# A change to a kernel

A Trainium2 kernel in raw Bass. Each change is traced through the code before it is run; then its result is given, and at the end why.

## The inputs

The reference program's inputs, by name, type and shape:

~~~text
L0_attn_x: float32 [4, 512, 512]
L0_attn_Wq: float32 [512, 16, 32]
L0_attn_bq: float32 [16, 32]
L0_attn_Wk: float32 [512, 16, 1]
L0_attn_bk: float32 [16, 1]
L0_attn_Wv: float32 [512, 16, 1]
L0_attn_bv: float32 [16, 1]
L0_ffn_weight: float32 [512, 512]
L0_ffn_bias: float32 [512]
L0_ffn_centroids: float32 [64, 512]
L0_ffn_assignments: int32 [512]
L0_c: float32 [4, 512]
L0_wmod: float32 [512, 3072]
L1_attn_w_q: float32 [512, 4096]
L1_attn_w_k: float32 [512, 1024]
L1_attn_w_v: float32 [512, 1024]
L1_attn_w_o: float32 [4096, 512]
L1_ffn_gate_wq: int32 [1792, 512]
L1_ffn_gate_scale: float32 [1792]
L1_ffn_up_wq: int32 [1792, 512]
L1_ffn_up_scale: float32 [1792]
L1_ffn_down_wq: int32 [512, 1792]
L1_ffn_down_scale: float32 [512]
L1_c: float32 [4, 512]
L1_wmod: float32 [512, 3072]
~~~

## The kernel

This version passes the check below. Parts that the changes do not touch are left out, as marked.

~~~python
from contextlib import ExitStack
import concourse.bass as bass
from concourse import mybir
ALU = mybir.AluOpType
ACT = mybir.ActivationFunctionType
AX = mybir.AxisListType
F32 = mybir.dt.float32
F32R = mybir.dt.float32r
BF16 = mybir.dt.bfloat16
I32 = mybir.dt.int32
P = 128
EPS = 1e-5
# ... lines 13 to 16 left out
MOD_SA, MOD_CA, MOD_GA, MOD_SB, MOD_CB, MOD_GB = range(6)
def adaln_two_blocks(nc, x, Wq, bq, Wk, bk, Wv, bv, ffn_w, ffn_b, cent, assign, c0, wmod0,
                     w_q, w_k, w_v, w_o, gate_wq, gate_s, up_wq, up_s, down_wq, down_s, c1, wmod1, out):
    B, S, D = x.shape
# ... lines 21 to 23 left out
    NM = 6 * D // P
    E0, H0 = Wq.shape[1], Wq.shape[2]
# ... lines 26 to 32 left out
    QSCALE = float(HD) ** -0.5
    PAIR = 2
    assert D == 512 and S == 512 and E0 * H0 == D and GQ * HD == D and F % P == 0
# ... lines 36 to 42 left out
    with ctx:
# ... lines 44 to 50 left out
        ps = ctx.enter_context(nc.psum_tensor("ps", [P, 8, 512], F32))
# ... lines 52 to 61 left out
        def mods_finish(link, layer, turned_mods, first, end, tmp):
            m = mod[layer]
            span = slice(DC * first, DC * end)
            link(nc.vector.tensor_copy(m[:, span, :], turned_mods.rearrange("p (n b) -> p n b", b=B)[:, span, :]))
            for which in range(first, end):
                v = m[:, DC * which:DC * which + DC, :]
                if which in (MOD_CA, MOD_CB):
                    link(nc.vector.tensor_scalar(v, v, 1.0, None, ALU.add))
                if which in (MOD_GA, MOD_GB):
                    link(nc.vector.tensor_scalar(tmp[:, 0], v, 0.0, 2.0, ALU.is_ge, ALU.mult))
                    link(nc.vector.tensor_scalar(tmp[:, 0], tmp[:, 0], 1.0, None, ALU.subtract))
                    link(nc.vector.scalar_tensor_tensor(tmp[:, 1], v, -1.0, v, ALU.mult, ALU.max))
                    link(nc.vector.scalar_tensor_tensor(v, tmp[:, 1], GATE_MIN, tmp[:, 0], ALU.max, ALU.mult))
# ... lines 75 to 92 left out
        def modulate(dst, bank, layer, scale, shift, c, b):
            return nc.scalar.activation(dst, ps[:, bank, :], ACT.Identity,
                                        bias=mod[layer][:, DC * shift + c, b:b + 1],
                                        scale=mod[layer][:, DC * scale + c, b:b + 1])
# ... lines 97 to 130 left out
        with l0:
# ... lines 132 to 140 left out
            rows_full, rows_copied, mods_ps = (sem(n) for n in ("rows_full", "rows_copied", "mods_ps"))
            cT = sb(l0, "cT", [P, 2, DC, B], F32)
            mrow = sb(l0, "mrow", [B, 2, D], F32)
            tmp_g = sb(l0, "tmp_g", [P, 2, DC, B], F32)
# ... lines 145 to 152 left out
            def copy_mod(act, m, banks):
                act.wait_ge(rows_full, m + 1)
                if m >= 2:
                    act.wait_ge(mods_ps, m - 1)
                nc.scalar.activation(mrow[:, m % 2, :], ps[0:B, banks + m % 2, :], ACT.Copy).then_inc(rows_copied, 1)
            def turn_mod(pe, m, turned):
# ... lines 159 to 162 left out
                last.then_inc(mods_ps, 1)
            a = ExitStack()
            with a:
# ... lines 166 to 169 left out
                wcat = sb(a, "wcat", [P, DC, 3 * E0], F32)
                bq_in = sb(a, "bq_in", [P, D], F32)
                bcat = sb(a, "bcat", [P, 3 * E0], F32)
# ... lines 173 to 177 left out
                qkv = sb(a, "qkv", [P, TB, 3 * E0], F32)
                sc = sb(a, "sc", [P, TB, E0 * E0], F32)
                ex = sb(a, "ex", [P, TB, E0 * E0], F32)
                red = sb(a, "red", [P, 4, TB * E0], F32)
# ... lines 182 to 185 left out
                mods_done, chain = sem("mods_done"), sem("chain")
                var_done, std_done, xh_done, turned, hT_done = (sem(n) for n in ("var", "std", "xh", "turned", "hT"))
                projected, logits, ex_done, upd_done, wcat_done = (sem(n) for n in ("projected", "logits", "ex", "upd", "wcat"))
# ... lines 189 to 191 left out
                o_t = sb(a, "o_t", [P, 2, TB * E0], F32)
                LAST_VECTOR = TB // 2
                def gated(t, b):
                    by_head = lambda v: v.rearrange("p (d h) -> p d h", h=H0)
                    o = o_t[:, b % 2, t * E0:(t + 1) * E0].rearrange("p (d o) -> p d o", o=1).to_broadcast([P, E0, H0])
                    return by_head(upd[:, t, :]), by_head(gates_sb[:]), o
                BANK_R, BANK_T, BANK_P, BANK_G = 0, 2, 6, 7
                turned_mods = [ps[:, BANK_P, TB * 3 * E0 + k * NM * B:TB * 3 * E0 + (k + 1) * NM * B] for k in range(2)]
                at_c = TB * 3 * E0 + 2 * NM * B
                turned_c = ps[:, BANK_P, at_c:at_c + 2 * DC * B]
                MODS_BEHIND = {0: range(3, 5), 1: range(5, 7), 2: range(7, 8), 3: ()}
                with nc.Block() as block:
                    @block.sync
                    def _(sp):
# ... lines 206 to 213 left out
                        sp.dma_start(wcat[:, :, E0:2 * E0], Wk.rearrange("(c p) e o -> p c (e o)", p=P)).then_inc(ld_w, 16)
                        sp.dma_start(wcat[:, :, 2 * E0:3 * E0], Wv.rearrange("(c p) e o -> p c (e o)", p=P)).then_inc(ld_w, 16)
                        sp.dma_start(bq_in[:], bq.rearrange("(o e) h -> o (e h)", o=1).to_broadcast([P, D])).then_inc(ld_b, 16)
                        sp.dma_start(bcat[:, E0:2 * E0], bk.rearrange("e o -> o e").to_broadcast([P, E0])).then_inc(ld_b, 16)
                        sp.dma_start(bcat[:, 2 * E0:3 * E0], bv.rearrange("e o -> o e").to_broadcast([P, E0])).then_inc(ld_b, 16)
                        for b in range(1, B):
                            sp.dma_start(X[:, b * TB:(b + 1) * TB, :], x_t[b]).then_inc(ld_x[b], 16)
                            if b < 3:
                                load_wm(wm0[:, :, 2 * D * b:2 * D * (b + 1)], wmod0, b, ld_wm[b])
                        for k in range(3):
                            load_wm(wm1_b[:] if k == 0 else wm1_a[:, :, 2 * D * (k - 1):2 * D * k], wmod1, k, ld_wm[3 + k])
                        sp.dma_start(cen_in[:], cent).then_inc(ld_ffn, 16)
                        sp.dma_start(w_in[:], ffn_w.rearrange("(c p) i -> p c i", p=P)).then_inc(ld_ffn, 16)
                        sp.dma_start(bias_r[:], ffn_b.rearrange("(o d) -> o d", o=1).to_broadcast([P, D])).then_inc(ld_ffn, 16)
                        sp.dma_start(asg[:], assign.rearrange("(o d) -> o d", o=1).to_broadcast([NCL, D])).then_inc(ld_ffn, 16)
                        load_kv(sp, 0)
                        sp.wait_ge(ld_ffn, 64)
                        sp.wait_ge(kv_in, 32)
                    @block.gpsimd
                    def _(pool):
                        nc.gpsimd.memset(ident[:], 0.0).then_inc(consts, 1)
                        pool.wait_ge(consts, 1)
                        nc.gpsimd.affine_select(out=ident[:], in_=ident[:], compare_op=ALU.not_equal, fill=1.0,
                                                base=0, pattern=[[-1, P]], channel_multiplier=1).then_inc(consts, 1)
                        pool.wait_ge(consts, 2)
                        nc.gpsimd.tensor_copy(ident_b[:], ident[:]).then_inc(consts, 1)
                        for b in range(B):
                            pool.wait_ge(o_done, b + 1)
                            pool.wait_ge(gates_copied, b + 1)
                            tiles = range(LAST_VECTOR if b == B - 1 else 0, TB)
                            for t in tiles:
                                last = nc.gpsimd.tensor_tensor(*gated(t, b), ALU.mult)
                            last.then_inc(upd_done, 1)
                            pool.wait_ge(upd_done, b + 1)
                            for t in tiles:
                                x_ = X[:, b * TB + t, :]
                                last = nc.gpsimd.tensor_tensor(x_, x_, upd[:, t, :], ALU.add)
                            last.then_inc(x1_done, 1)
                    @block.scalar
                    def _(act):
                        act.wait_ge(ld_c, 32)
                        nc.scalar.activation(c_in[:], c_in[:], ACT.Silu).then_inc(silu_done, 1)
                        act.wait_ge(ct_turned, 1)
                        nc.scalar.activation(cT[:], turned_c.rearrange("p (l c b) -> p l c b", l=2, b=B), ACT.Copy).then_inc(ct_copied, 1)
                        def root(b):
                            act.wait_ge(var_done, b + 1)
                            nc.scalar.activation(std[:], mv[:, :, 1], ACT.Sqrt).then_inc(std_done, 1)
                        def transposed(b):
                            if b == 0:
                                act.wait_ge(mods_done, 1)
                            else:
                                act.wait_ge(projected, b)
                            for c in range(DC):
                                act.wait_ge(turned, DC * b + c + 1)
                                modulate(hT[:, c, :], BANK_T + c, 0, MOD_CA, MOD_SA, c, b).then_inc(hT_done, 1)
                        def copy_rows(m):
                            copy_mod(act, m, BANK_R)
                        root(0)
                        copy_rows(0)
                        copy_rows(1)
                        root(1)
                        transposed(0)
                        copy_rows(2)
# ... lines 277 to 288 stand in the diff
                                copy_rows(m)
                    @block.vector
                    def _(dve):
                        n_chain = [0]
                        def link(ins):
                            n_chain[0] += 1
                            ins.then_inc(chain, 1)
                            dve.wait_ge(chain, n_chain[0])
                        def statistics(b):
                            dve.wait_ge(ld_x[b], 16)
                            if b >= 1:
                                dve.wait_ge(xh_done, b)
                            tile_stats(link, X[:, b * TB:(b + 1) * TB, :], stats, mv).then_inc(var_done, 1)
                        def normal(b):
                            dve.wait_ge(std_done, b + 1)
                            if b >= 1:
                                dve.wait_ge(turned, DC * b)
                            normalise(link, X[:, b * TB:(b + 1) * TB, :], mv, std, xh).then_inc(xh_done, 1)
                        statistics(0)
                        normal(0)
                        dve.wait_ge(ld_w, 48)
                        for c in range(DC):
                            last = nc.vector.tensor_reduce(wcat[:, c, 0:E0], wq_in[:, c, :].rearrange(
                                "p (e h) -> p e h", h=H0), AX.X, ALU.add)
                        last.then_inc(wcat_done, 1)
                        dve.wait_ge(ld_b, 48)
                        link(nc.vector.tensor_reduce(bcat[:, 0:E0], bq_in[:].rearrange("p (e h) -> p e h", h=H0),
                                                     AX.X, ALU.add))
                        statistics(1)
                        normal(1)
                        dve.wait_ge(mods_ps, 2)
# ... lines 320 to 329 stand in the diff
                                                         .to_broadcast([P, TB, 3 * E0]), ALU.add))
                            s4 = sc[:].rearrange("p t (d e) -> p t d e", e=E0)
                            row = lambda k: qkv[:, :, k * E0:(k + 1) * E0].rearrange("p t (o e) -> p t o e", o=1) \
                                .to_broadcast([P, TB, E0, E0])
                            col = qkv[:, :, 0:E0].rearrange("p t (d o) -> p t d o", o=1).to_broadcast([P, TB, E0, E0])
                            link(nc.vector.tensor_tensor(s4, col, row(1), ALU.mult))
                            s3 = sc[:].rearrange("p t (d e) -> p (t d) e", e=E0)
                            e3 = ex[:].rearrange("p t (d e) -> p (t d) e", e=E0)
# ... lines 338 to 343 stand in the diff
                            link(nc.vector.tensor_reduce(red[:, 1], e3, AX.X, ALU.add))
                            link(nc.vector.tensor_tensor(s4, ex[:].rearrange("p t (d e) -> p t d e", e=E0), row(2), ALU.mult))
                            link(nc.vector.tensor_reduce(red[:, 2], s3, AX.X, ALU.add))
                            link(nc.vector.reciprocal(red[:, 1], red[:, 1]))
                            if b >= 2:
                                dve.wait_ge(upd_done, b - 1)
                            nc.vector.tensor_tensor(o_t[:, b % 2, :], red[:, 2], red[:, 1], ALU.mult).then_inc(o_done, 1)
                            if b + 2 < B:
                                normal(b + 2)
                        dve.wait_ge(o_done, B)
                        dve.wait_ge(gates_copied, B)
                        dve.wait_ge(x1_done, B - 1)
                        for t in range(LAST_VECTOR):
                            last = nc.vector.tensor_tensor(*gated(t, B - 1), ALU.mult)
                        last.then_inc(last_upd, 1)
                        dve.wait_ge(last_upd, 1)
                        for t in range(LAST_VECTOR):
                            x_ = X[:, (B - 1) * TB + t, :]
                            nc.vector.tensor_tensor(x_, x_, upd[:, t, :], ALU.add)
                        dve.wait_ge(mods_ps, MODS_EARLY)
                        mods_finish(link, 0, turned_mods[0], MOD_SB, 6, tmp_g)
                        mods_finish(link, 1, turned_mods[1], MOD_SA, MOD_GA, tmp_g)
                    @block.tensor
                    def _(pe):
                        pe.wait_ge(consts, 2)
                        pe.wait_ge(silu_done, 1)
                        for layer in range(2):
                            for c in range(DC):
                                k = (layer * DC + c) * B
                                last = nc.tensor.transpose(turned_c[:, k:k + B], c_in[:, layer, c * P:(c + 1) * P],
                                                           ident[0:B, 0:B])
                        last.then_inc(ct_turned, 1)
                        def turn(b):
                            pe.wait_ge(xh_done, b + 1)
                            for c in range(DC):
                                if b >= 1:
                                    pe.wait_ge(hT_done, DC * (b - 1) + c + 1)
                                turn_chunk(BANK_T + c, xh, c).then_inc(turned, 1)
                        def make_rows(m):
                            layer, which = MODS[m]
                            wm = wm0[:, :, which * D:(which + 1) * D] if layer == 0 else wm1_b[:, :, which * D:(which + 1) * D]
                            make_mod(pe, m, BANK_R, wm)
                        def turn_rows(m):
                            turn_mod(pe, m, turned_mods[MODS[m][0]])
                        turn(0)
                        pe.wait_ge(ct_copied, 1)
                        make_rows(0)
                        make_rows(1)
                        turn_rows(0)
                        turn_rows(1)
# ... lines 394 to 399 stand in the diff
                            for t in range(TB):
                                for c in range(DC):
                                    last = nc.tensor.matmul(ps[:, BANK_P, t * 3 * E0:(t + 1) * 3 * E0],
                                                            hT[:, c, t * P:(t + 1) * P], wcat[:, c, :],
                                                            start=(c == 0), stop=(c == DC - 1))
                            last.then_inc(projected, 1)
                            if b + 1 < B:
                                turn(b + 1)
# ... lines 408 to 418 stand in the diff
                wT = [sb(f, f"wT{i}", [P, DC, D], F32R) for i in range(2)]
                cenT = sb(f, "cenT", [P, DC, NCL], F32)
                stats = sb(f, "stats", [P, NT, 6], F32)
                mv = sb(f, "mv", [P, TB, 2], F32)
                shift = sb(f, "shift", [P, NT], F32)
                std = sb(f, "std", [P, TB], F32)
                xh = sb(f, "xh", [P, TB, D], F32)
                hT = sb(f, "hT", [P, DC, S], F32)
                hP = [sb(f, f"hP{i}", [P, 2, DC, S], F32R) for i in range(2)]
                dense = sb(f, "dense", [P, NT, D], F32)
                wf = dense[:, NT - DC:, :]
                lg = sb(f, "lg", [P, TB, NCL], F32)
                pr = sb(f, "pr", [P, TB, NCL], F32)
                top = sb(f, "top", [P, TB, NCL], F32)
                red = sb(f, "red", [P, 3, TB], F32)
                qsel = sb(f, "qsel", [P, NT], F32)
                topc = sb(f, "topc", [P, NCL], F32)
                topv = sb(f, "topv", [NCL, 2], F32)
                ones = sb(f, "ones", [NCL, P], F32)
                selb = sb(f, "selb", [NCL, P], F32)
                clid = sb(f, "clid", [NCL, 1], I32)
                clidf = sb(f, "clidf", [NCL, 1], F32)
                onehot = asg[:].bitcast(F32)
                ROW_LO = 32
                with ExitStack() as early:
                    bias_hi = sb(early, "bias_hi", [ROW_LO + 1, D], F32R)
                rsel = sb(f, "rsel", [P, D], F32)
                bias_p = sb(f, "bias_p", [ROW_LO + 1, D], F32R)
                ones_p = sb(f, "ones_p", [ROW_LO + 1, P], F32R)
                gsel = sb(f, "gsel", [P, B, D], F32)
                names_ = ("chain", "var", "std", "xh", "turned", "hT", "hi", "lo", "cen_ps", "cenT", "w_ps", "wf", "w_hi",
                          "w_lo", "lgps", "lg", "ex", "iota", "zeroed", "bias_hi", "bias", "top_done", "top_ps", "selb", "rsel_ps",
                          "rsel", "gate_ps", "gsel", "dense", "drained", "u_done", "x2", "stored",
                          "var_2", "std_2", "rstd_2", "xh_2", "turned_2", "hf_2", "hi_2", "lo_2")
                s = {n: sem("f_" + n) for n in names_}
                BANK_L, BANK_X = 0, 1
                BANK_T, BANK_D = 2, 6
                turned_late = ps[:, BANK_X, 2 * P:2 * P + NM * B]
                with nc.Block() as block:
                    @block.sync
                    def _(sp):
                        for t in range(NT):
                            sp.wait_ge(s["x2"], t + 1)
                            sp.dma_start(mid_t[t // TB][:, t % TB, :], X[:, t, :]).then_inc(s["stored"], 16)
                        sp.wait_ge(s["stored"], 16 * NT)
                    @block.gpsimd
                    def _(pool):
                        nc.gpsimd.iota(clid[:], pattern=[[0, 1]], base=0, channel_multiplier=1).then_inc(s["iota"], 1)
                        nc.gpsimd.memset(bias_p[:].bitcast(F32), 0.0).then_inc(s["zeroed"], 1)
                        nc.gpsimd.memset(ones_p[:].bitcast(F32), 1.0).then_inc(s["zeroed"], 1)
                        nc.gpsimd.memset(ones[:], 1.0).then_inc(s["zeroed"], 1)
                        nc.gpsimd.memset(top[:], 0.0).then_inc(s["zeroed"], 1)
                        for c in range(DC):
                            pool.wait_ge(s["wf"], c + 1)
                            pool.wait_ge(s["w_hi"], c + 1)
                            nc.gpsimd.tensor_tensor(wT[1][:, c, :], wf[:, c, :], wT[0][:, c, :].bitcast(F32),
# ... lines 475 to 479 left out
                    def _(act):
# ... lines 481 to 483 left out
                        def transposed(b):
# ... lines 485 to 489 left out
                            for c in range(DC):
                                act.wait_ge(s["turned"], DC * b + c + 1)
                                modulate(hT[:, c, :], BANK_T + c, 0, MOD_CB, MOD_SB, c, b).then_inc(s["hT"], 1)
                                modulate(hP[0][:, b % 2, c, :], BANK_T + c, 0, MOD_CB, MOD_SB, c, b).then_inc(s["hi"], 1)
# ... lines 494 to 511 left out
                        for b in range(B):
# ... lines 513 to 515 left out
                            nc.scalar.activation(lg[:], lg[:], ACT.Exp, scale=1.0 / TEMPERATURE).then_inc(s["ex"], 1)
# ... lines 517 to 524 left out
                        for i in range(PAIR):
# ... lines 526 to 529 left out
                            for t in range(TB * i, TB * (i + 1)):
                                last = nc.scalar.activation(xh[:, t % TB, :], X[:, t, :], ACT.Identity, bias=shift[:, t:t + 1],
                                                            scale=rstd_2[:, t:t + 1])
# ... lines 533 to 546 left out
                    def _(dve):
# ... lines 548 to 569 left out
                        for b in range(B):
# ... lines 571 to 583 left out
                            dve.wait_ge(s["ex"], b + 1)
# ... lines 585 to 648 left out
                        dve.wait_ge(mods_ps, len(MODS))
                        mods_finish(link, 1, turned_late, MOD_GA, 6, tmp_g)
# ... lines 651 to 728 left out
        with a:
            NP = PAIR * TB
            UNITS = PAIR * GQ
# ... lines 732 to 763 left out
            def round_part(dst, src):
                nc.gpsimd.sem_inc(waits_seen, 1)
# ... lines 766 to 778 left out
            with at:
# ... lines 780 to 817 left out
                STEP_Q = {u: u + 2 for u in range(UNITS - 2)}
# ... lines 819 to 834 left out
                with nc.Block() as block:
# ... lines 836 to 850 left out
                    def _(pool):
# ... lines 852 to 864 left out
                        pool.sem_inc(wo_split, GQ)
# ... lines 866 to 888 left out
                    def _(pe):
                        pe.sem_inc(job_full, 1)
                        for b in range(B):
                            gate_rows(pe, BANK_G[b], 1, MOD_GA, b).then_inc(gates_full, 1)
                        for pair in range(B // PAIR):
# ... lines 894 to 909 left out
                            with pe.Fori(NKV * pair, NKV * (pair + 1)) as g:
# ... lines 911 to 1003 left out
                                for u in range(UNITS):
# ... lines 1005 to 1008 left out
                                    if u in STEP_Q:
                                        if STEP_Q[u] < GQ:
                                            split_done(3 + STEP_Q[u])
                                        q_project(STEP_Q[u])
# ... lines 1013 to 1023 left out
                    def _(act):
# ... lines 1025 to 1027 left out
                        act.sem_inc(exp_done, TB)
                        for b in range(B):
                            act.wait_ge(gates_full, b + 1)
                            nc.scalar.activation(gate_r[:, b, :], ps[:, BANK_G[b], :], ACT.Copy).then_inc(gates_copied, 1)
                        for pair in range(B // PAIR):
                            if pair >= 1:
                                act.wait_ge(t_full, NTJ * NKV * pair)
                                load_rows(pair)
                            for i in range(PAIR if pair >= 1 else 0):
                                for c in range(DC):
                                    act.wait_ge(n_turned, DC * (PAIR * (pair - 1) + i) + c + 1)
                                    modulate(hf[:, i, c, :], BANK_H[i][c], 1, MOD_CA, MOD_SA, c, PAIR * pair + i).then_inc(n_hf, 1)
                            with act.Fori(NKV * pair, NKV * (pair + 1)) as g:
                                def hi(name, dst, first, scale=1.0):
                                    j = JOB[name]
                                    act.wait_ge(job_full, full(g, JOBS[j]))
                                    bank = ps[:, BANK_J + j % 2, :]
                                    nc.scalar.activation(first, bank[:, 0:P], ACT.Copy, scale=scale)
                                    nc.scalar.activation(dst, bank[:, S - dst.shape[-1]:], ACT.Copy, scale=scale).then_inc(job_hi, 1)
                                def v_copy(b):
                                    j = JOB[f"V{b}"]
                                    act.wait_ge(job_full, full(g, JOBS[j]))
                                    nc.scalar.activation(vT[:], ps[:, BANK_J + j % 2, :], ACT.Copy).then_inc(v_copied, 1)
                                def exps(u, some):
                                    for n in some:
                                        i, bank, col = SC[n]
                                        if n < 3:
                                            act.wait_ge(max_done, UNITS * TB * g + (TB * u + (1, 2, 4)[n]))
                                        nc.scalar.activation(pe_[:, u % 2, PO[i]:PO[i] + KEYS[i]], ps[:, BANK_S + bank, col:col + KEYS[i]],
                                                             ACT.Exp, bias=nmax[:, u % 2, i:i + 1], scale=-1.0,
                                                             accum_out=rsum[:, u % 2, i:i + 1]).then_inc(exp_done, 1)
                                def turned_hi(name, dst, col, single=None, single_col=0):
                                    act.wait_ge(t_full, turned(g, name))
                                    bank = ps[:, BANK_T + TJOB[name] % 2, :]
                                    if single is not None:
                                        nc.scalar.activation(single, bank[:, single_col:single_col + P], ACT.Copy)
                                    nc.scalar.activation(dst, bank[:, col:col + dst.shape[-1]], ACT.Copy).then_inc(t_hi, 1)
                                def t_part(u, k):
                                    first, N, _, _ = PVS[k]
                                    dst = pt[0][:, first:first + N]
                                    if k == 1:
                                        turned_hi(f"{u}.{k}", dst, P, pt_last[:])
                                    else:
                                        turned_hi(f"{u}.{k}", dst, 0)
                                def v_part(b):
                                    turned_hi(f"V{b}", V[0][:, b].rearrange("p t d -> p (t d)"), 0, v_last[:, b, :], (TB - 1) * P)
                                hi_q = lambda u: hi(f"Q{u}", qT[0][:, u % 2, :], q_first[:, u % 2, :], QSCALE)
                                v_copy(0)
                                hi("K0", kT[0][:, 0, :], k_first[:, 0, :])
                                hi_q(0)
                                v_part(0)
                                hi("K1", kT[0][:, 1, :], k_first[:, 1, :])
                                exps(0, range(4))
                                hi_q(1)
                                v_copy(1)
                                for u in range(UNITS):
# ... lines 1084 to 1095 stand in the diff
                                        v_part(1)
                        act.wait_ge(job_full, NJ * NKV * (B // PAIR) + 1 - NP)
                        for q in range(3):
                            load_weights(nc.scalar.dma_start, q)
                        nc.scalar.dma_start(xt[:, 0], mid_t[0]).then_inc(ld_xm, 16)
                        act.wait_ge(stored, 16 * NP)
                        nc.scalar.dma_start(at_first[:], att_t[0]).then_inc(ld_at_first, 16)
                        load_weights(nc.scalar.dma_start, 3)
                        nc.scalar.activation(rstd_2[:, 0:1], rstd_2[:, 0:1], ACT.Sqrt)
                        for q in range(WB):
                            cast_weights(act, q)
                    @block.vector
                    def _(dve):
                        dve.sem_inc(t_ready, 2)
                        dve.sem_inc(o_ready, 1)
                        dve.sem_inc(acc_done, NP)
                        dve.wait_ge(masked, 2)
                        for pair in range(B // PAIR):
                            for i in range(PAIR if pair >= 1 else 0):
                                dve.wait_ge(ld_x[i], 16 * pair)
                                for t in range(TB):
                                    n = (PAIR * pair + i) * TB + t
                                    last = nc.vector.tensor_scalar(rows(i, t), rows(i, t), mv_2[:, n, 0:1], rstd_2[:, n:n + 1],
                                                                   ALU.subtract, ALU.mult)
                                last.then_inc(n_xh, 1)
                            for i in range(PAIR if pair >= 1 else 0):
                                for c in range(DC + 1):
                                    n = DC * (PAIR * (pair - 1) + i) + c
                                    if c < DC:
                                        dve.wait_ge(n_hf, n + 1)
                                        nc.vector.tensor_copy(hT[0][:, c, i * S:(i + 1) * S], hf[:, i, c, :]).then_inc(n_hi, 1)
                                    if c >= 1:
                                        dve.wait_ge(n_hi, n)
                                        nc.vector.tensor_tensor(hT[1][:, c - 1, i * S:(i + 1) * S], hf[:, i, c - 1, :],
                                                                hT[0][:, c - 1, i * S:(i + 1) * S].bitcast(F32),
                                                                ALU.subtract).then_inc(n_lo, 1)
                            with dve.Fori(NKV * pair, NKV * (pair + 1)) as g:
                                def lo(name, dst, hi_part, done, scale=1.0):
                                    j = JOB[name]
                                    dve.wait_ge(job_hi, NKQ * g + (KQ_JOBS.index(name) + 1))
                                    nc.vector.scalar_tensor_tensor(dst, ps[:, BANK_J + j % 2, S - dst.shape[-1]:], scale, hi_part.bitcast(F32),
                                                                   ALU.mult, ALU.subtract).then_inc(done, 1)
                                def lo_kq(name, dst, hi_part, scale=1.0):
                                    lo(name, dst, hi_part, kq_ready, scale)
                                def lo_q(u):
                                    lo_kq(f"Q{u}", qT[1][:, u % 2, :], qT[0][:, u % 2, :], QSCALE)
                                def maxima(u):
                                    for n, (i, bank, col) in enumerate(SC):
                                        if n < 3:
                                            dve.wait_ge(s_full, UNITS * TB * g + (TB * u + (1, 2, 4)[n]))
                                            dve.sem_inc(waits_seen, 1)
                                        v = ps[:, BANK_S + bank, col:col + KEYS[i]]
                                        nc.vector.tensor_tensor_reduce(out=v, in0=v, in1=mask[:, TB * P - KEYS[i]:], scale=-1.0,
                                                                       scalar=3e38, op0=ALU.add, op1=ALU.min,
                                                                       accum_out=nmax[:, u % 2, i:i + 1]).then_inc(max_done, 1)
                                def scale_rows(u):
                                    dve.wait_ge(exp_done, UNITS * TB * g + (TB * (u + 1) + TB))
                                    nc.vector.reciprocal(rinv[:, u % 2, :], rsum[:, u % 2, :]).then_inc(rinv_done, 1)
                                    dve.wait_ge(rinv_done, UNITS * g + (u + 1))
                                    for i in range(TB):
                                        v = pe_[:, u % 2, PO[i]:PO[i] + KEYS[i]]
                                        nc.vector.tensor_scalar(v, v, rinv[:, u % 2, i:i + 1], None, ALU.mult).then_inc(p_ready, 1)
                                def turned_lo(name, dst, hi_part, col):
                                    dve.wait_ge(t_hi, turned(g, name))
                                    nc.vector.tensor_tensor(dst, ps[:, BANK_T + TJOB[name] % 2, col:col + dst.shape[-1]],
                                                            hi_part.bitcast(F32), ALU.subtract).then_inc(t_ready, 1)
                                def t_part(u, k):
                                    first, N, _, _ = PVS[k]
                                    turned_lo(f"{u}.{k}", pt[1][:, first:first + N], pt[0][:, first:first + N], P if k == 1 else 0)
                                def v_part(b):
                                    flat = lambda t: t[:, b].rearrange("p t d -> p (t d)")
                                    turned_lo(f"V{b}", flat(V[1]), flat(V[0]), 0)
                                def add_out(t):
                                    j = JOB[f"W{t}"]
                                    dve.wait_ge(job_full, full(g, JOBS[j]))
                                    nc.vector.tensor_tensor(acc[:, t, :], acc[:, t, :], ps[:, BANK_J + j % 2, :], ALU.add) \
                                        .then_inc(acc_done, 1)
                                lo_kq("K0", kT[1][:, 0, :], kT[0][:, 0, :])
                                lo_q(0)
                                v_part(0)
                                lo_kq("K1", kT[1][:, 1, :], kT[0][:, 1, :])
                                maxima(0)
                                scale_rows(0)
                                lo_q(1)
                                for u in range(UNITS):
                                    if u + 1 < UNITS:
# ... lines 1182 to 1192 stand in the diff
                                        add_out(t)
                                    dve.wait_ge(o_hi, UNITS * g + (u + 1))
                                    nc.vector.tensor_tensor(oT[1][:, u // GQ, u % GQ, :], ps[:, BANK_V, :],
                                                            oT[0][:, u // GQ, u % GQ, :].bitcast(F32), ALU.subtract) \
                                        .then_inc(o_ready, 1)
                                    if u == 0:
                                        v_part(1)
                                for t in range(TB, NP):
                                    add_out(t)
        second.close()
        f = ExitStack()
        with f:
            sb(f, "kept_xt", [P, 2, TB, D], F32)
            sb(f, "kept_xh", [P, TB, D], F32)
            with ExitStack() as early:
                sb(early, "kept_at", [P, TB, D], F32)
                dsc = sb(early, "dsc", [P, D], F32)
            hd = [sb(f, f"hd{i}", [P, FC, S], F32R) for i in (1, 0)][::-1]
            gw = sb(f, "gw", [P, DC, F], F32R)
            uw = sb(f, "uw", [P, DC, F], F32R)
            dw = sb(f, "dw", [P, FC, D], F32R)
            gsc = sb(f, "gsc", [P, FC], F32)
            usc = sb(f, "usc", [P, FC], F32)
            dgb = sb(f, "dgb", [P, B, D], F32)
            at = sb(f, "at", [P, 2, D], F32)
            stats = sb(f, "stats", [P, TB, 6], F32)
            mv = sb(f, "mv", [P, TB, 2], F32)
            std = sb(f, "std", [P, TB], F32)
            xh = xh_m
            hT = [sb(f, f"hT{i}", [P, DC, S], F32R) for i in range(2)]
            sg = sb(f, "sg", [P, 2, S], F32)
            hid = sb(f, "hid", [P, 2, S], F32)
            hf, yt = sg, hid
            s = {n: sem("m_" + n) for n in ("x3", "stat", "stat_seen", "agg", "var", "std", "rstd", "xh", "turned", "hf", "hi",
                                            "lo", "gate", "up", "sg", "hid", "hhi", "hlo", "down", "yt", "y",
                                            "w_turned", "prepped", "gates", "dgb", "ld_dsc", "st")}
            ld_s = sem("ld_s")
            s["ld_x"], s["cast"] = ld_xm, cast_done
            ld_at = [sem(f"ld_at{k}") for k in range(2)]
            BANK_T, BANK_W = 4, 5
            J_STAT, J_ROOT = 6, 12
            NW = 3 * FC
            AHEAD = 2
            with nc.Block() as block:
                @block.sync
                def _(sp):
                    def next_weights(q):
                        sp.wait_ge(s["cast"], q - WB + 1)
                        load_weights(sp.dma_start, q)
                    for q in range(WB, 2 * WB):
                        next_weights(q)
                    sp.dma_start(dsc[:], down_s.rearrange("(o d) -> o d", o=1).to_broadcast([P, D])).then_inc(s["ld_dsc"], 16)
                    with nc.allow_non_contiguous_dma("scales with the hidden width on partitions"):
                        sp.dma_start(gsc[:], gate_s.rearrange("(j p) -> p j", p=P)).then_inc(ld_s, 16)
                        sp.dma_start(usc[:], up_s.rearrange("(j p) -> p j", p=P)).then_inc(ld_s, 16)
                    for q in range(2 * WB, NW // 3):
# ... lines 1249 to 1277 left out
                def _(pool):
                    def add_attention(n, slot):
                        for t in range(TB):
                            pool.wait_ge(s["ld_x"], 16 * n + 32)
                            pool.wait_ge(ld_at[t % 2], 32 * n + 16 * (t // 2 + 1))
                            pool.sem_inc(waits_seen, 1)
# ... lines 1284 to 1289 left out
                def _(act):
# ... lines 1291 to 1296 left out
                    def modulated(r, b):
                        for c in range(DC):
                            act.wait_ge(s["turned"], DC * r + (c + 1))
                            act.wait_ge(s["lo"], DC * r + (c + 1))
                            bias = mod[1][:, DC * MOD_SB + c, bass.ds(b, 1)]
                            scale = mod[1][:, DC * MOD_CB + c, bass.ds(b, 1)]
                            for dst, done in ((hf[:, c % 2, :], "hf"), (hT[0][:, c, :], "hi")):
                                nc.scalar.activation(dst, ps[:, BANK_T + c, :], ACT.Identity, bias=bias, scale=scale) \
                                    .then_inc(s[done], 1)
                    def batch(n, first):
                        for j in range(FC):
                            act.wait_ge(s["gate"], FC * n + (j + 1))
                            act.wait_ge(s["hid"], FC * n + (j + 1))
                            nc.scalar.activation(sg[:, j % 2, :], ps[:, 2 * (j % 2), :], ACT.Silu,
                                                 scale=gsc[:, j:j + 1]).then_inc(s["sg"], 1)
# ... lines 1312 to 1319 left out
                    act.sem_inc(s["hi"], DC)
# ... lines 1321 to 1329 left out
                def _(dve):
# ... lines 1331 to 1333 left out
                    def variances(r):
                        dve.wait_ge(s["stat"], TB * r + TB)
                        dve.sem_inc(s["stat_seen"], 1)
# ... lines 1337 to 1390 left out
                    dve.sem_inc(s["hid"], 2)
                    dve.sem_inc(s["lo"], 2)
                    dve.sem_inc(s["hlo"], 1)
# ... lines 1394 to 1501 left out
~~~

## The check

Each version is built for the chip and then run in the instruction-level simulator with its race detector on. The run must end, and the outputs must be finite and agree with the reference within bounds. A version can fail by a data race, a semaphore race, a deadlock, NaN or inf, wrong values, a read of memory that it has not written, or a refusal by the build. The simulator fills memory that was never written with NaN and refuses most reads of bytes that still belong to an earlier tile.

## Change 1, to the kernel above

~~~diff
--- before.py
+++ after.py
@@ -277,12 +277,12 @@
                         for b in range(B):
                             if b + 1 < B:
                                 transposed(b + 1)
+                            act.wait_ge(logits, b + 1)
+                            nc.scalar.activation(ex[:], sc[:], ACT.Exp, scale=float(E0) ** -0.5).then_inc(ex_done, 1)
                             act.wait_ge(gates_ps, b + 1)
                             if b >= 1:
                                 act.wait_ge(x1_done, b)
                             nc.scalar.activation(gates_sb[:], ps[:, BANK_G, :], ACT.Copy).then_inc(gates_copied, 1)
-                            act.wait_ge(logits, b + 1)
-                            nc.scalar.activation(ex[:], sc[:], ACT.Exp, scale=float(E0) ** -0.5).then_inc(ex_done, 1)
                             if b + 2 < B:
                                 root(b + 2)
                             for m in MODS_BEHIND[b]:
@@ -320,10 +320,6 @@
                         mods_finish(link, 0, turned_mods[0], MOD_SA, MOD_GA, tmp_g)
                         dve.sem_inc(mods_done, 1)
                         for b in range(B):
-                            if b == 0:
-                                dve.wait_ge(mods_ps, 3)
-                                mods_finish(link, 0, turned_mods[0], MOD_GA, MOD_SB, tmp_g)
-                                dve.sem_inc(mods_done, 1)
                             dve.wait_ge(projected, b + 1)
                             pv = ps[:, BANK_P, 0:TB * 3 * E0].rearrange("p (t k) -> p t k", t=TB)
                             link(nc.vector.tensor_tensor(qkv[:], pv, bcat[:].rearrange("p (o k) -> p o k", o=1)
@@ -338,6 +334,10 @@
                             wide = lambda v: v.rearrange("p (k o) -> p k o", o=1).to_broadcast([P, TB * E0, E0])
                             link(nc.vector.tensor_reduce(red[:, 0], s3, AX.X, ALU.max))
                             nc.vector.tensor_tensor(s3, s3, wide(red[:, 0]), ALU.subtract).then_inc(logits, 1)
+                            if b == 0:
+                                dve.wait_ge(mods_ps, 3)
+                                mods_finish(link, 0, turned_mods[0], MOD_GA, MOD_SB, tmp_g)
+                                dve.sem_inc(mods_done, 1)
                             if b + 2 < B:
                                 statistics(b + 2)
                             dve.wait_ge(ex_done, b + 1)
@@ -394,6 +394,8 @@
                         make_rows(2)
                         pe.wait_ge(wcat_done, 1)
                         for b in range(B):
+                            if b == 0:
+                                turn_rows(2)
                             pe.wait_ge(hT_done, DC * (b + 1))
                             if b >= 1:
                                 pe.wait_ge(logits, b)
@@ -408,11 +410,13 @@
                             if b >= 1:
                                 pe.wait_ge(gates_copied, b)
                             else:
-                                turn_rows(2)
+                                make_rows(3)
                                 pe.wait_ge(mods_done, 2)
                             gate_rows(pe, BANK_G, 0, MOD_GA, b).then_inc(gates_ps, 1)
                             for m in MODS_BEHIND[b]:
-                                make_rows(m)
+                                if m > 3:
+                                    make_rows(m)
+                            for m in MODS_BEHIND[b]:
                                 turn_rows(m)
             f = ExitStack()
             with f:
@@ -1084,12 +1088,12 @@
                                     if u + 1 < UNITS:
                                         exps(u + 1, (0, 1))
                                     t_part(u, 0)
+                                    t_part(u, 1)
                                     if u + 1 < UNITS:
                                         exps(u + 1, (2, 3))
-                                    t_part(u, 1)
+                                    t_part(u, 2)
                                     if u in STEP_Q:
                                         hi_q(STEP_Q[u])
-                                    t_part(u, 2)
                                     act.wait_ge(o_full, UNITS * g + (u + 1))
                                     nc.scalar.activation(oT[0][:, u // GQ, u % GQ, :], ps[:, BANK_V, :], ACT.Copy).then_inc(o_hi, 1)
                                     if u == 0:
@@ -1182,11 +1186,11 @@
                                         maxima(u + 1)
                                     t_part(u, 0)
                                     t_part(u, 1)
-                                    if u in STEP_Q:
-                                        lo_q(STEP_Q[u])
                                     for t in STEP_W.get(u, ())[0:1]:
                                         add_out(t)
                                     t_part(u, 2)
+                                    if u in STEP_Q:
+                                        lo_q(STEP_Q[u])
                                     if u + 1 < UNITS:
                                         scale_rows(u + 1)
                                     for t in STEP_W.get(u, ())[1:2]:
~~~

### Trace

1. Hunks in order.
 - ACT, line 277: `ex` exp moves ahead of the `gates_sb` copy (`logits`, `gates_ps`, `x1_done`, bank 7).
 - DVE, 320 and 338: the layer-0 GA `mods_finish` with its `mods_ps` 3 wait and `mods_done` inc moves from before `projected` to after `logits` (bank 6, `tmp_g`, `mod[0]`).
 - PE, 394 and 408: `turn_rows(2)` moves before projection 0; `make_rows(3)` precedes the `mods_done` 2 wait; the other makes precede the turns (banks 0, 1, 6).
 - ACT, 1084: `t_part(u,1)` moves ahead of `exps(u+1,(2,3))`, `hi_q` behind `t_part(u,2)`.
 - DVE, 1182: `lo_q` moves behind the first `add_out` and `t_part(u,2)`.

2. Can early `turn_rows(2)` starve? It needs row 2 copied. ACT runs `transposed(0)`, then `copy_rows(2)`. `transposed(0)` needs `mods_done` 1, which DVE gives after `mods_ps` 2, from turns 0 and 1. `turned` 1 to 4 come from `turn(0)`. `copy_rows(2)` needs `rows_full` 3 from `make_rows(2)`, issued earlier, and `mods_ps` 1. No cycle.

3. Does that write to bank 6 meet DVE's SA/CA read of bank 6? Each instruction there is linked, then `dve.sem_inc(mods_done, 1)`; ACT waits for it before copying row 2. The body of `turn_mod` is left out, but it must consume that copied row. DVE then sits at `projected` 1, so no reader is active.

4. Projection 0 now follows the row-2 transposes in bank 6. Does `start=(c == 0)` erase them? The Trainium skill's PSUM page says a first matmul clears bits over the bank, not data. The projection columns are 0 to `TB * 3 * E0` and `turned_mods` begins after them, so the values remain for the later read.

5. After `projected` 1, DVE reads `pv` in bank 6 without having waited for `mods_ps` 3. PE meanwhile does `turn(1)` in banks 2 to 5 and `make_rows(3)` in bank 1, then stops at `pe.wait_ge(mods_done, 2)`. That inc follows `pv`, `logits` and the GA reads in DVE order, with links. Turns 3 and 4 and projection 1 come later, so neither DVE read overlaps a PE write there.

6. Row counts, batch 0: make 3 uses bank 1, last read by copy 1, which turn 1 required. Make 4 uses bank 0, read by copy 2, required by turn 2. ACT does exp, gate copy, root 2, copies 3 and 4; copy 4 needs `mods_ps` 3, already given. Turns 3 and 4 follow. Batch 1: makes 5 and 6 need copies 3 and 4, both done; copy 6 needs `mods_ps` 5, given by turn 4. Batch 2: row 7 alone; batch 3 none. The two mrow slots and two banks suffice.

7. Turn 5 writes bank 6 while DVE may read `pv` for batch 1? Copy 5 stands behind ACT's exp, which waits for `logits` 2, issued after the linked `pv` read. Ordered; batch 2 likewise with `logits` 3.

8. Gates and exp: for b=0, `gates_ps` 1 needs `mods_done` 2, and DVE reaches it before waiting on `ex_done` 1. For b=1, the gate copy waits `x1_done` 1, which needs `o_done` 1 and `gates_copied` 1, both from batch 0. PE's batch-1 `gates_copied` 1 is likewise earlier. At b=3 the exp waits `logits` 4, which needs no gate 3. `ex` for b+1 is written after `logits` b+2, hence after DVE's linked reads of `ex` for b.

9. Attention: does `t_part(u,1)` lose a needed `max_done` wait? It still waits `t_full`; ACT's preceding `o_full` wait covers the previous unit's outputs. The exps' maxima come at the head of DVE's step and need none of the moved work. The last unit has no following exps.

10. `hi_q(u+2)` now waits behind u.2, and `lo_q` behind W and u.2. Could PE demand `kq_ready` before issuing transpose u.2? A W job two places after Q shares its bank; the remaining PE order (1013 to 1023) and `STEP_W` are left out. On printed lines, the first W uses the other bank if adjacent, the second is consumed after `lo_q`, and `job_hi` keeps its order. u=0 and u=5 act alike; u=6, 7 have no Q.

11. The printed lines give no fault. The riskiest new access is DVE's `pv` read without the earlier `mods_ps` 3 wait; `pe.wait_ge(mods_done, 2)` closes it. The residual risk is a bank cycle around `lo_q` in the unprinted PE loop. The forecast is a pass.

Verdict before the run: it passes the check (chance of passing: 80 in 100).

### Result

The version passed the check.

## Why change 1 passed

A near version failed with a data race:

~~~text
PsumBankConflict: PSUM bank conflict (core 0): DVE READ(ps) and the earlier PE WRITE(ps) both use PSUM bank 6, partitions 0-31, and nothing orders them: the earlier instruction is PE instruction #80 and engine DVE is only synchronized with PE instructions through #60.
Prior Instruction I-526 :  PE Matmult out=[dt.float32@ps_set+3308:[[4096, 128], [1, 4]]] in=[dt.float32@ident_1_set:[[128, 4], [1, 4]], dt.float32@mrow_41_set+384:[[1024, 4], [1, 128]]] start_tensor_calc=True stop_tensor_calc=True is_transpose=True tile_size=(32, 128) tile_position=(0, 0)  update:S[mods_ps_39]++1
[cut]
~~~

From that version to this one:

~~~diff
--- before.py
+++ after.py
@@ -395,4 +395,6 @@
                         pe.wait_ge(wcat_done, 1)
                         for b in range(B):
+                            if b == 0:
+                                turn_rows(2)
                             pe.wait_ge(hT_done, DC * (b + 1))
                             if b >= 1:
@@ -409,5 +411,4 @@
                                 pe.wait_ge(gates_copied, b)
                             else:
-                                turn_rows(2)
                                 make_rows(3)
                                 pe.wait_ge(mods_done, 2)
~~~

The weak spot is PSUM bank 6. It holds both the projections, `ps[:, BANK_P, 0:TB * 3 * E0]`, and the turned modulation rows. The change moves DVE's `dve.wait_ge(mods_ps, 3)` from before the `pv` read to after `logits`. In the kernel before the change, that wait ordered the row-2 transposes before the read; now only `dve.wait_ge(projected, b + 1)` can order them before it.

What keeps it right is `turn_rows(2)` placed before projection 0. Its transposes precede the matmul carrying `last.then_inc(projected, 1)`, and the Trainium skill's tensor-engine page says matmuls complete in program order. So `projected` 1 also covers the transposes.

The near version had `turn_rows(2)` after `turn(1)`, behind that increment. Its message names a PE transpose (#80) reading `mrow` at +384 and incrementing `mods_ps`: the fourth chunk in slot 0, which fits row 2. DVE was synchronized only through #60, likely the last projection-0 matmul. The DVE instruction is cut; likely it is the `pv` read.

The columns need not overlap: the message counts bank and partitions, and the skill's PSUM page likewise reports collisions per bank and 32-partition quadrant. The turns of rows 3 and 4 stay behind `pe.wait_ge(mods_done, 2)`.

On a chip. No chip run of this version is shown, and a pass in the simulator leaves that open.

The trace in hindsight. The forecast was right. Step 5 sees that DVE reads `pv` without the `mods_ps` 3 wait and clears the later turns, but never says that turn 2 precedes the `projected` increment, which is the deciding order; step 4 notes that projection 0 follows the row-2 transposes, but only to ask whether their values survive.

Step 11 is false: "`pe.wait_ge(mods_done, 2)` closes it". That line also stands in the near version, which raced; of the turns it holds back only 3 and later. For turn 2 the closing order is its place ahead of `last.then_inc(projected, 1)`.

Step 10 rests on left-out lines (`STEP_W`, the PE order) and takes `UNITS` as 8, though `GQ` is not printed. The pass settles its bank-cycle doubt for the simulator. Step 3 rests on the unseen body of `turn_mod`.

To carry over. When a consumer's wait is moved behind a read of a shared PSUM bank, check that every producer write to that bank, other columns included, precedes the increment the read still waits on, or is held until after the read.
